# Recurrence stage of the decoder layer: ordering between the Activation, DVE and PE users of the projection PSUM banks

A Trainium2 kernel in raw Bass, reviewed for correctness before it was run.

## The reference

~~~python
import numpy as np
import jax
import jax.numpy as jnp
def _softmax(x, axis=-1):
    return jax.nn.softmax(x, axis=axis)
def _gelu(x):
    return jax.nn.gelu(x, approximate=True)
def _silu(x):
    return jax.nn.silu(x)
def _sigmoid(x):
    return jax.nn.sigmoid(x)
def _layernorm(x, axis=-1, eps=1e-05):
    m = jnp.mean(x, axis=axis, keepdims=True)
    v = jnp.var(x, axis=axis, keepdims=True)
    return (x - m) / jnp.sqrt(v + eps)
def _scatter_add(tgt, idx, src, axis=0):
    return tgt.at[idx].add(src)
def _segment_sum(src, seg, n):
    return jax.ops.segment_sum(src, seg, n)
kernel_name = 'mk_decoder_postln_d1_seqx_r4_6a3bc6'
def setup_inputs(seed: int=0):
    np.random.seed(seed)
    _w = jnp.asarray
    def _rec_inputs():
        import jax
        import jax.numpy as jnp
        _rk = jax.random.key(seed)
        x = -0.0002928 + 1 * jax.random.normal(jax.random.fold_in(_rk, 1), (64, 128, 256), jnp.float32)
        _lenS = 128 - jax.random.randint(jax.random.fold_in(_rk, 7), (64,), 0, max(1, 128 // 4) + 1, jnp.int32)
        _lenS2 = 128 - jax.random.randint(jax.random.fold_in(_rk, 8), (64,), 0, max(1, 128 // 4) + 1, jnp.int32)
        _ctx_1024P = jax.random.normal(jax.random.fold_in(_rk, 11), (64, 16, 256), jnp.float32)
        _ctx_1024c = jax.random.dirichlet(jax.random.fold_in(_rk, 511), 0.3 * jnp.ones((16,), jnp.float32), (64, 128))
        _ctx_1024t = jnp.einsum('bsk,bkd->bsd', _ctx_1024c, _ctx_1024P)
        _ctx_1024t = _ctx_1024t * jax.lax.rsqrt(jnp.mean(jnp.square(_ctx_1024t)) + 1e-12) * 0.953939
        ctx_1024 = -1.39393e-06 + 0.999914 * (_ctx_1024t + 0.3 * jax.random.normal(jax.random.fold_in(_rk, 611), (64, 128, 256), jnp.float32))
        return (x, ctx_1024)
    x, ctx_1024 = _rec_inputs()
    def _L0_attn_setup():
        import jax, jax.numpy as jnp
        import numpy as np
        B, S, D, H = (4, 512, 256, 16)
        HD = D // H
        LB = 0.0
        EPS = 1e-05
        key = jax.random.key(seed)
        ks = jax.random.split(key, 8)
        s = 1.0 / np.sqrt(D)
        W = lambda k: jax.random.normal(k, (D, D), jnp.float32) * s
        return {'x': jax.random.normal(ks[0], (B, S, D), jnp.float32), 'Wq': W(ks[1]), 'Wk': W(ks[2]), 'Wv': W(ks[3]), 'Wf': W(ks[4]), 'bf': jnp.zeros((D,), jnp.float32), 'Wg': W(ks[5]), 'Wout': W(ks[6]), 'gamma': jnp.ones((D,), jnp.float32), 'beta': jnp.zeros((D,), jnp.float32)}
    _L0_attn_all = _L0_attn_setup()
    _L0_attn_in = {k: v for k, v in _L0_attn_all.items() if k in ('Wq', 'Wk', 'Wv', 'Wf', 'bf', 'Wg', 'Wout', 'gamma', 'beta')}
    del _L0_attn_all
    def _L0_xattn_setup():
        import jax, jax.numpy as jnp
        import numpy as np
        import math
        EMBED_DIM = 256
        NUM_HEADS = 16
        HEAD_DIM = EMBED_DIM // NUM_HEADS
        SCALE = math.sqrt(HEAD_DIM)
        key = jax.random.key(seed)
        ks = jax.random.split(key, 12)
        B, S, D = (2, 512, EMBED_DIM)
        s = 1.0 / math.sqrt(D)
        return {'query': jax.random.normal(ks[0], (B, S, D), jnp.float32), 'key': jax.random.normal(ks[1], (B, S, D), jnp.float32), 'value': jax.random.normal(ks[2], (B, S, D), jnp.float32), 'Wq': jax.random.normal(ks[3], (D, D), jnp.float32) * s, 'bq': jax.random.normal(ks[4], (D,), jnp.float32) * 0.01, 'Wk': jax.random.normal(ks[5], (D, D), jnp.float32) * s, 'bk': jax.random.normal(ks[6], (D,), jnp.float32) * 0.01, 'Wv': jax.random.normal(ks[7], (D, D), jnp.float32) * s, 'bv': jax.random.normal(ks[8], (D,), jnp.float32) * 0.01, 'Wo': jax.random.normal(ks[9], (D, D), jnp.float32) * s, 'bo': jax.random.normal(ks[10], (D,), jnp.float32) * 0.01}
    _L0_xattn_all = _L0_xattn_setup()
    _L0_xattn_in = {k: v for k, v in _L0_xattn_all.items() if k in ('Wq', 'bq', 'Wk', 'bk', 'Wv', 'bv', 'Wo', 'bo')}
    del _L0_xattn_all
    def _L0_ffn_setup():
        import jax, jax.numpy as jnp
        import numpy as np
        BLOCK = 32
        W_BITS = 4
        ACT_BITS = 16
        def act_qdq(x):
            qmax = 2.0 ** (ACT_BITS - 1) - 1.0
            scale = jnp.maximum(jnp.max(jnp.abs(x)) / qmax, 1e-12)
            return jnp.clip(jnp.round(x / scale), -qmax - 1.0, qmax) * scale
        def fixed_qdq_u16(x):
            scale = 1.0 / 65536.0
            return jnp.clip(jnp.round(x / scale), 0.0, 65535.0) * scale
        def lpbq_dequant(w):
            O, I = w.shape
            qmax = 2.0 ** (W_BITS - 1) - 1.0
            wb = w.reshape(O, I // BLOCK, BLOCK)
            s = jnp.maximum(jnp.max(jnp.abs(wb), axis=-1, keepdims=True) / qmax, 1e-12)
            wq = jnp.clip(jnp.round(wb / s), -qmax - 1.0, qmax) * s
            return wq.reshape(O, I)
        key = jax.random.key(seed)
        k1, k2, k3, k4 = jax.random.split(key, 4)
        B, S, H, I = (2, 1024, 256, 768)
        x = jax.random.normal(k1, (B, S, H), jnp.float32)
        w_gate = jax.random.normal(k2, (I, H), jnp.float32) * 0.02
        w_up = jax.random.normal(k3, (I, H), jnp.float32) * 0.02
        w_down = jax.random.normal(k4, (H, I), jnp.float32) * 0.02
        return {'x': x, 'w_gate': w_gate, 'w_up': w_up, 'w_down': w_down}
    _L0_ffn_all = _L0_ffn_setup()
    _L0_ffn_in = {k: v for k, v in _L0_ffn_all.items() if k in ('w_gate', 'w_up', 'w_down')}
    del _L0_ffn_all
    return {'x': x, 'ctx_1024': ctx_1024, 'L0_attn_Wq': _L0_attn_in['Wq'], 'L0_attn_Wk': _L0_attn_in['Wk'], 'L0_attn_Wv': _L0_attn_in['Wv'], 'L0_attn_Wf': _L0_attn_in['Wf'], 'L0_attn_bf': _L0_attn_in['bf'], 'L0_attn_Wg': _L0_attn_in['Wg'], 'L0_attn_Wout': _L0_attn_in['Wout'], 'L0_attn_gamma': _L0_attn_in['gamma'], 'L0_attn_beta': _L0_attn_in['beta'], 'L0_xattn_Wq': _L0_xattn_in['Wq'], 'L0_xattn_bq': _L0_xattn_in['bq'], 'L0_xattn_Wk': _L0_xattn_in['Wk'], 'L0_xattn_bk': _L0_xattn_in['bk'], 'L0_xattn_Wv': _L0_xattn_in['Wv'], 'L0_xattn_bv': _L0_xattn_in['bv'], 'L0_xattn_Wo': _L0_xattn_in['Wo'], 'L0_xattn_bo': _L0_xattn_in['bo'], 'L0_ffn_w_gate': _L0_ffn_in['w_gate'], 'L0_ffn_w_up': _L0_ffn_in['w_up'], 'L0_ffn_w_down': _L0_ffn_in['w_down']}
def reference(x, ctx_1024, L0_attn_Wq, L0_attn_Wk, L0_attn_Wv, L0_attn_Wf, L0_attn_bf, L0_attn_Wg, L0_attn_Wout, L0_attn_gamma, L0_attn_beta, L0_xattn_Wq, L0_xattn_bq, L0_xattn_Wk, L0_xattn_bk, L0_xattn_Wv, L0_xattn_bv, L0_xattn_Wo, L0_xattn_bo, L0_ffn_w_gate, L0_ffn_w_up, L0_ffn_w_down):
    import jax
    import jax.numpy as jnp
    def _L0_attn_ref(x, Wq, Wk, Wv, Wf, bf, Wg, Wout, gamma, beta):
        import jax, jax.numpy as jnp
        import numpy as np
        B, S, D, H = (4, 512, 256, 16)
        HD = D // H
        LB = 0.0
        EPS = 1e-05
        b, s, d = x.shape
        q = (x @ Wq).reshape(b, s, H, HD)
        k = (x @ Wk).reshape(b, s, H, HD)
        v = (x @ Wv).reshape(b, s, H, HD)
        fg = jax.nn.sigmoid(x @ Wf + bf).reshape(b, s, H, HD)
        fg = LB + (1.0 - LB) * fg
        qs, ks_, vs, gs = (jnp.moveaxis(t, 1, 0) for t in (q, k, v, fg))
        def step(state, inp):
            qt, kt, vt, gt = inp
            state = state * gt[..., None] + vt[..., None] * kt[..., None, :]
            out_t = jnp.einsum('bhij,bhj->bhi', state, qt)
            return (state, out_t)
        state0 = jnp.zeros((b, H, HD, HD), x.dtype)
        _, outs = jax.lax.scan(step, state0, (qs, ks_, vs, gs))
        out = jnp.moveaxis(outs, 0, 1).reshape(b, s, d)
        mu = out.mean(-1, keepdims=True)
        var = out.var(-1, keepdims=True)
        out = (out - mu) * jax.lax.rsqrt(var + EPS) * gamma + beta
        out = out * jax.nn.silu(x @ Wg)
        return out @ Wout
    def _L0_xattn_ref(query, key, value, Wq, bq, Wk, bk, Wv, bv, Wo, bo):
        import jax, jax.numpy as jnp
        import numpy as np
        import math
        EMBED_DIM = 256
        NUM_HEADS = 16
        HEAD_DIM = EMBED_DIM // NUM_HEADS
        SCALE = math.sqrt(HEAD_DIM)
        B, S, D = query.shape
        H, Hd = (NUM_HEADS, HEAD_DIM)
        def proj(x, W, b):
            return (x @ W.T + b).reshape(B, S, H, Hd).transpose(0, 2, 1, 3)
        Q = proj(query, Wq, bq)
        K = proj(key, Wk, bk)
        V = proj(value, Wv, bv)
        scores = jnp.einsum('bhqd,bhkd->bhqk', Q, K) / SCALE
        attn = jax.nn.softmax(scores, axis=-1)
        out = jnp.einsum('bhqk,bhkd->bhqd', attn, V)
        out = out.transpose(0, 2, 1, 3).reshape(B, S, D)
        return out @ Wo.T + bo
    def _L0_ffn_ref(x, w_gate, w_up, w_down):
        import jax, jax.numpy as jnp
        import numpy as np
        BLOCK = 32
        W_BITS = 4
        ACT_BITS = 16
        def act_qdq(x):
            qmax = 2.0 ** (ACT_BITS - 1) - 1.0
            scale = jnp.maximum(jnp.max(jnp.abs(x)) / qmax, 1e-12)
            return jnp.clip(jnp.round(x / scale), -qmax - 1.0, qmax) * scale
        def fixed_qdq_u16(x):
            scale = 1.0 / 65536.0
            return jnp.clip(jnp.round(x / scale), 0.0, 65535.0) * scale
        def lpbq_dequant(w):
            O, I = w.shape
            qmax = 2.0 ** (W_BITS - 1) - 1.0
            wb = w.reshape(O, I // BLOCK, BLOCK)
            s = jnp.maximum(jnp.max(jnp.abs(wb), axis=-1, keepdims=True) / qmax, 1e-12)
            wq = jnp.clip(jnp.round(wb / s), -qmax - 1.0, qmax) * s
            return wq.reshape(O, I)
        x = act_qdq(x)
        up = act_qdq(x @ lpbq_dequant(w_up).T)
        gate = act_qdq(x @ lpbq_dequant(w_gate).T)
        sig = fixed_qdq_u16(jax.nn.sigmoid(gate))
        gate = act_qdq(gate * sig)
        o = act_qdq(gate * up)
        return o @ lpbq_dequant(w_down).T
    x = _layernorm(x + _L0_attn_ref(x, L0_attn_Wq, L0_attn_Wk, L0_attn_Wv, L0_attn_Wf, L0_attn_bf, L0_attn_Wg, L0_attn_Wout, L0_attn_gamma, L0_attn_beta), axis=-1)
    x = _layernorm(x + _L0_xattn_ref(x, ctx_1024, ctx_1024, L0_xattn_Wq, L0_xattn_bq, L0_xattn_Wk, L0_xattn_bk, L0_xattn_Wv, L0_xattn_bv, L0_xattn_Wo, L0_xattn_bo), axis=-1)
    x = _layernorm(x + _L0_ffn_ref(x, L0_ffn_w_gate, L0_ffn_w_up, L0_ffn_w_down), axis=-1)
    return x
_drawn_inputs = setup_inputs
def setup_inputs(seed=0):
    import zlib
    import numpy as np
    out = dict(_drawn_inputs(seed))
    spreads = {'L0_attn_bf': (0.0, 0.497), 'L0_attn_gamma': (1.0, 0.2), 'L0_attn_beta': (0.0, 0.1)}
    factors = {'L0_xattn_bq': 27.777, 'L0_xattn_bk': 64.0, 'L0_xattn_bv': 6.8, 'L0_xattn_bo': 6.248}
    for name, (base, spread) in spreads.items():
        noise = np.random.default_rng([zlib.crc32(name.encode()), seed]).standard_normal(out[name].shape)
        drawn = base * np.exp(spread * noise) if base else spread * noise
        out[name] = jnp.asarray(drawn.astype(out[name].dtype))
    for name, factor in factors.items():
        out[name] = (out[name] * factor).astype(out[name].dtype)
    return out
~~~

## The kernel before

This version failed with a data race:

~~~text
PsumBankConflict: PSUM bank conflict (core 0): Activation READ(rec_f1) and the earlier DVE READ(rec_f1) both use PSUM bank 1, partitions 0-31, and nothing orders them: the earlier instruction is DVE instruction #74 and engine Activation is only synchronized with DVE instructions through #73. Two engines may not access one 2048-byte PSUM bank within the same 32-partition quadrant at the same time, reads included and whether or not their bytes overlap (here partitions 0-127 on DVE and 0-127 on Activation): the bank is one single-ported RAM per partition and the hardware does not arbitrate. On trn2 the NEFF runs to completion and NRT reports TRAINIUM_NC_ERROR_TYPE_PSUM_COLLISION (NRT_EXEC_COMPLETED_WITH_ERR, code 1004), a colliding read can return corrupted data and a colliding Activation or DVE write is mostly dropped; measured for every pairing of a PE write, an Activation read or write and a DVE read or write in one block, clean across quadrants and across banks. Order the two with a semaphore wait, or put them on different banks. (neuron-cc's scheduler fences such pairs, in a pass concourse does not run; Tile serializes the accesses to each PSUM bank.)
[cut]
~~~

Parts that the change does not touch are left out, as marked.

~~~python
from contextlib import ExitStack
import concourse.bass as bass
from concourse import mybir
ALU = mybir.AluOpType
ACT = mybir.ActivationFunctionType
AX = mybir.AxisListType
F32 = mybir.dt.float32
F16 = mybir.dt.float16
BF16 = mybir.dt.bfloat16
I16 = mybir.dt.int16
U16 = mybir.dt.uint16
RMAX = bass.bass_isa.ReduceOp.max
P = 128
B, S, D = 64, 128, 256
H, HD = 16, 16
KC = D // P
HALF = 2
HH = H // HALF
FF = 768
FC = FF // P
QBLOCK = 32
EPS = 1e-5
MAGIC = 12582912.0
MAGIC16 = 192.0
QMAX = 32767.0
TINY = 1e-12
SIG_TOP = 65535.0 / 65536.0
# ... lines 28 to 41 left out
def setup_block(nc, t, w):
    with ExitStack() as ctx:
        def sb(name, shape, dt=F32):
            return ctx.enter_context(nc.sbuf_tensor(name, shape, dt))
        def sem(name):
            return ctx.enter_context(nc.semaphore(name))
        XW = ["xq", "xk", "xv", "xo"]
# ... lines 49 to 51 left out
        NB_U, NB_D = D // QBLOCK, FF // QBLOCK
# ... lines 53 to 61 left out
        tps = [ctx.enter_context(nc.psum_tensor(f"setup_ps{i}", [P, 512], F32)) for i in range(2)]
# ... lines 63 to 69 left out
        NT = 16 // 4 + 2 * FC * KC // 4 + KC * FC // 4
        with nc.Block() as block:
# ... lines 72 to 97 left out
            def _(dve):
                V = nc.vector
# ... lines 100 to 144 left out
                    return tps[(n - 1) % 2]
                for i in range(4):
                    src = bank()
                    V.tensor_copy(t["w_x"][:, i].rearrange("p k o -> p (k o)"), src[:]).then_inc(taken, 1)
                for hi, lo in ([(t["w_uh"], t["w_ul"])] * (2 * FC * KC // 4) + [(t["w_dh"], t["w_dl"])] * (KC * FC // 4)):
                    src = bank()
                    g = n - 5 if hi is t["w_uh"] else n - 5 - 2 * FC * KC // 4
                    h_, l_ = hi[:, g * 512:(g + 1) * 512], lo[:, g * 512:(g + 1) * 512]
                    c.did(V.tensor_copy(h_, src[:]))
                    c.wait()
                    V.tensor_tensor(l_, src[:], h_, ALU.subtract).then_inc(taken, 1)
                dve.wait_ge(row_made, 1)
                c.did(V.tensor_copy(cdt[:], tps[0][0:1, 0:D]))
                c.wait()
                dve.sem_inc(quantised, 1)
                dve.wait_ge(row_made, 2)
                V.tensor_copy(t["top_d"][:], tps[1][:, 0:D]).then_inc(taken, 1)
            @block.tensor
            def _(pe):
                T = nc.tensor
                ident = t["ident"]
                pe.wait_ge(quantised, 1)
                n = 0
                def four(parts):
                    nonlocal n
                    if n >= 2:
                        pe.wait_ge(taken, n - 1)
                    for j, src in enumerate(parts):
                        m = T.transpose(tps[n % 2][:, j * P:(j + 1) * P], src, ident[:])
                    m.then_inc(turned, 1)
                    n += 1
                for i in range(4):
                    four([raw[:, i, oc, kc * P:(kc + 1) * P] for kc in range(KC) for oc in range(KC)])
                up = [rawf[:, a, c_, kc * P:(kc + 1) * P] for kc in range(KC) for a in range(2) for c_ in range(FC)]
                for g in range(len(up) // 4):
                    four(up[4 * g:4 * g + 4])
                dn = [rawd[:, oc, c_ * P:(c_ + 1) * P] for c_ in range(FC) for oc in range(KC)]
                for g in range(len(dn) // 4):
                    four(dn[4 * g:4 * g + 4])
                pe.wait_ge(taken, NT)
                for oc in range(KC):
                    m = T.transpose(tps[0][0:1, oc * P:(oc + 1) * P], cdm[:, oc:oc + 1], ident[:])
                m.then_inc(row_made, 1)
                pe.wait_ge(quantised, 2)
                T.matmul(tps[1][:, 0:D], ones[:], cdt[:], start=True, stop=True).then_inc(row_made, 1)
def recurrence_block(nc, t, x_d, o_d):
    NP = B // 2
    NC = 4
    CH = P // NC
    NR = 4
    SUB = CH // NR
    FLOOR = -18.0
    NE = 3 + NR
    EXPS = NR + NE - 1
    TAKES = 7
    with ExitStack() as ctx:
        def sb(name, shape, dt=F32):
            return ctx.enter_context(nc.sbuf_tensor(name, shape, dt))
        def sem(name):
            return ctx.enter_context(nc.semaphore(name))
        def bank(name):
            return ctx.enter_context(nc.psum_tensor(name, [P, 512], F32))
        until = sb("rec_until", [P, P])
        marks = sb("rec_marks", [P, NR + 3, P])
        sums_of = sb("rec_sums_of", [P, NE, P], F16)
        parity = sb("rec_parity", [P, 2])
        eights = sb("rec_eights", [P, P // SUB])
        sixteens = sb("rec_sixteens", [P, HH])
        hidden = sb("rec_hidden", [P, NR])
        ones_row = sb("rec_ones_row", [1, P])
        ones_col = sb("rec_ones_col", [P, 1])
        xs = sb("rec_x", [P, 2, 2, D])
        xT = sb("rec_xT", [P, KC, 2 * P])
        kT = sb("rec_kT", [P, 2, KC, 2 * P])
        qm = sb("rec_qm", [P, 2, KC, 2, 2 * P])
        v = sb("rec_v", [P, 2, 2 * D])
        zc = sb("rec_z", [P, 2 * D])
        ez = sb("rec_ez", [P, 2 * D])
        nl = sb("rec_nl", [P, 2 * D])
        nh = sb("rec_nh", [P, 2 * D], F16)
        nlo = sb("rec_nlo", [P, 2 * D], F16)
        spare = t["x2"].rearrange("p b d -> p (b d)")
        cut = [0, 2 * (EXPS - NR) * 2 * D, 2 * EXPS * 2 * D, 2 * EXPS * 2 * D + 2 * H * P]
        e = spare[:, cut[0]:cut[1]].rearrange("p (s k n) -> p s k n", s=2, k=EXPS - NR)
        um = spare[:, cut[1]:cut[2]].rearrange("p (s r n) -> p s r n", s=2, r=NR)
        mt = spare[:, cut[2]:cut[3]].rearrange("p (b h n) -> p b h n", b=2, h=H)
        wa = sb("rec_wa", [P, 2, 2 * D])
        tmp = sb("rec_tmp", [P, 2 * H, NR + 2, HD])
        o = sb("rec_o", [P, 2, 2 * D])
        F = [bank("rec_f0"), bank("rec_f1")]
        E = [bank("rec_e0"), bank("rec_e1")]
        M = [bank("rec_m0"), bank("rec_m1")]
        O = [bank("rec_o0"), bank("rec_o1")]
        loaded = [sem(f"rec_loaded{i}") for i in range(2)]
        stored = [sem(f"rec_stored{i}") for i in range(2)]
        names = """marked consts consts_ready x_made xT_ready vf_made v_ready z_ready ez_ready lg_ready n_ready q_made q_ready
            k_made k_ready e_made e_ready w_ready mt_made mt_ready o_made o_taken added out_ready seen""".split()
        q = {n: sem("rec_" + n) for n in names}
        def steps(eng, step):
            step(0, 0, 0, True, False)
            with eng.Fori(0, (NP - 2) // 2) as j:
                for u in range(2):
                    step(2 * j + 1 + u, (1 + u) % 2, j + u, True, True)
            step(NP - 1, 1, (NP - 2) // 2, True, True)
            step(NP, 0, NP // 2, False, True)
        def rows(j):
            return slice(CH * j, CH * (j + 1))
        def taken_after(k):
            return TAKES + min(k, 5) + (2 if k > 5 else 0)
        with nc.Block() as block:
            @block.sync
            def _(sp):
                def load(pair, slot):
                    sp.dma_start(xs[:, slot], x_d[bass.ds(2 * pair, 2)].rearrange("b t d -> t b d")).then_inc(loaded[slot], 16)
                def store(pair, slot):
                    sp.wait_ge(q["out_ready"], pair + 1)
                    sp.dma_start(o_d[bass.ds(2 * pair, 2)].rearrange("b t d -> t b d"),
                                 o[:, slot].rearrange("p (b d) -> p b d", b=2)).then_inc(stored[slot], 16)
                for s in range(2):
                    sp.sem_inc(stored[s], 16)
                load(0, 0)
                load(1, 1)
                with sp.Fori(0, NP // 2 - 1) as j:
                    for u in range(2):
                        sp.wait_ge(q["x_made"], 2 * j + u + 1)
                        load(2 * j + 2 + u, u)
                        store(2 * j + u, u)
                store(NP - 2, 0)
                store(NP - 1, 1)
                for s in range(2):
                    sp.wait_ge(stored[s], 16 + 8 * NP)
            @block.gpsimd
            def _(pool):
                G = nc.gpsimd
                G.memset(until[:], 1.0).then_inc(q["marked"], 1)
                G.memset(marks[:], 1.0).then_inc(q["marked"], 1)
                pool.wait_ge(q["marked"], 2)
                def keep(out, pattern, base):
                    G.affine_select(out=out, in_=out, compare_op=ALU.is_ge, fill=0.0, base=base, pattern=pattern,
                                    channel_multiplier=-1).then_inc(q["marked"], 1)
                keep(until[:], [[1, P]], 0)
                for r in range(NR):
                    keep(marks[:, r].rearrange("p (c w) -> p c w", c=NC), [[CH, NC], [0, CH]], SUB * r + SUB // 2 - 1)
                keep(marks[:, NR].rearrange("p (c w) -> p c w", w=SUB), [[SUB, P // SUB], [0, SUB]], SUB // 2 - 1)
                keep(marks[:, NR + 1].rearrange("p (c w) -> p c w", c=2), [[2 * CH, 2], [0, 2 * CH]], CH - 1)
                keep(marks[:, NR + 2], [[0, P]], 2 * CH - 1)
            @block.tensor
            def _(pe):
                T = nc.tensor
                ident = t["ident"]
                wr = t["w_rec"]
                def turn(p, s, before):
                    pe.wait_ge(loaded[s], 16 * (before + 1))
                    wait_if(pe, q["k_ready"], p)
                    for kc in range(KC):
                        for b in range(2):
                            m = T.transpose(F[0][:, (2 * kc + b) * P:(2 * kc + b + 1) * P],
                                            xs[:, s, b, kc * P:(kc + 1) * P], ident[:])
                    m.then_inc(q["x_made"], 1)
                def value_gate(p, b):
                    if b == 0:
                        wait_if(pe, q["q_ready"], 2 * p)
                    pe.wait_ge(q["xT_ready"], p + 1)
                    bank_ = F[1 - b]
                    for kc in range(KC):
                        T.matmul(bank_[:], xT[:, kc, b * P:(b + 1) * P], wr[:, kc, 2:4].rearrange("p a d -> p (a d)"),
                                 start=(kc == 0), stop=False)
                    T.matmul(bank_[:, D:], ones_row[:], t["bf_row"][:], start=False, stop=True).then_inc(q["vf_made"], 1)
                def across(p, i, bank_, b, done):
                    pe.wait_ge(q["v_ready"], 2 * p + b + 1)
                    pe.wait_ge(q["z_ready"], 2 * p + b + 1)
                    for oc in range(KC):
                        for kc in range(KC):
                            m = T.matmul(bank_[:, oc * 2 * P:(oc + 1) * 2 * P], wr[:, kc, i, oc * P:(oc + 1) * P],
                                         xT[:, kc], start=(kc == 0), stop=(kc == KC - 1))
                    m.then_inc(done, 1)
                def scores(n, s, b, d):
                    if b == 0 and d == 0:
                        pe.wait_ge(q["q_ready"], 2 * n + 2)
                        pe.wait_ge(q["k_ready"], n + 1)
                    wait_if(pe, q["mt_ready"], 8 * n + 4 * b + 2 * d)
                    toks = slice(b * P, (b + 1) * P)
                    for oc in range(KC):
                        for u in range(2):
                            r = rows(2 * d + u)
                            m = T.matmul(M[u][:, oc * 2 * P:(oc + 1) * 2 * P].rearrange("p (m n) -> p m n", m=2),
                                         kT[r, s, oc, toks], qm[r, s, oc, :, toks], start=True, stop=True)
                            if oc == KC - 1:
                                m.then_inc(q["mt_made"], 1)
                def exponents(p, s, k):
                    if k == 0:
                        pe.wait_ge(q["consts_ready"], 1)
                        pe.wait_ge(q["n_ready"], 2 * p + 2)
                        wait_if(pe, q["e_ready"], EXPS * p - 1)
                    else:
                        wait_if(pe, q["e_ready"], EXPS * p + (0 if k == 1 else NR + k - 2))
                    bank_ = E[(s + k) % 2]
                    for half_ in (nh, nlo):
                        m = T.matmul(bank_[:], sums_of[:, k], half_[:], start=(half_ is nh), stop=(half_ is nlo))
                    m.then_inc(q["e_made"], 1)
                def inside(n, s, b, g):
                    k = 2 * b + g
                    if k == 0:
                        pe.wait_ge(q["w_ready"], 2 + 2 * n + 2)
                    if g == 0:
                        pe.wait_ge(q["mt_ready"], 8 * n + 4 * b + 4)
                    pe.wait_ge(q["o_taken"], TAKES * n + taken_after(k - 2 + 1) if k >= 2 else TAKES * n + 5 + k * 2)
                    pe.sem_inc(q["seen"], 1)
                    for h in range(HH):
                        for c in range(NC):
                            hd = HH * g + h
                            m = T.matmul(O[k % 2][rows(c), h * NR * HD:(h + 1) * NR * HD].rearrange("p (r i) -> p r i", r=NR),
                                         mt[rows(c), b, hd, rows(c)],
                                         e[rows(c), s, 0:NR, b * D + hd * HD:b * D + (hd + 1) * HD], start=True, stop=True)
                    m.then_inc(q["o_made"], 1)
                def before_half(n):
                    pe.wait_ge(q["o_taken"], TAKES * n + taken_after(3))
                    pe.sem_inc(q["seen"], 1)
                    for b in range(2):
                        for hd in range(H):
                            at = slice(b * D + hd * HD, b * D + (hd + 1) * HD)
                            m = T.matmul(O[0][2 * CH:, at], mt[0:2 * CH, b, hd, 2 * CH:], wa[0:2 * CH, 1, at], start=True, stop=True)
                    m.then_inc(q["o_made"], 1)
                def before_quarter(n):
                    pe.wait_ge(q["o_taken"], TAKES * n + taken_after(4))
                    pe.sem_inc(q["seen"], 1)
                    for b in range(2):
                        for hd in range(H):
                            at = slice(b * D + hd * HD, b * D + (hd + 1) * HD)
                            for c in (0, 2):
                                m = T.matmul(O[1][rows(c + 1), at], mt[rows(c), b, hd, rows(c + 1)], wa[rows(c), 0, at],
                                             start=True, stop=True)
                    m.then_inc(q["o_made"], 1)
                def step(p, s, before, front, back):
                    n, so = p - 1, 1 - s
                    if front:
                        turn(p, s, before)
                    if back:
                        scores(n, so, 0, 0)
                    if front:
                        value_gate(p, 0)
                    if back:
                        scores(n, so, 0, 1)
                    if front:
                        value_gate(p, 1)
                    if back:
                        scores(n, so, 1, 0)
                    if front:
                        across(p, 0, F[1], 0, q["q_made"])
                    if back:
                        scores(n, so, 1, 1)
                    if front:
                        across(p, 1, F[0], 1, q["k_made"])
                    for k in range(6):
                        if back:
                            if k < 4:
                                inside(n, so, k // 2, k % 2)
                            elif k == 4:
                                before_half(n)
                            else:
                                before_quarter(n)
                        if front:
                            exponents(p, s, k)
                    if front:
                        exponents(p, s, 6)
                steps(pe, step)
            @block.scalar
            def _(act):
                A = nc.scalar
                A.preload_act_table_set("natural_log_exp_and_others")
                def step(p, s, before, front, back):
                    if not front:
                        return
                    act.wait_ge(q["x_made"], p + 1)
                    A.activation(xT.rearrange("p k n -> p (k n)"), F[0][:], ACT.Copy).then_inc(q["xT_ready"], 1)
                    act.wait_ge(q["w_ready"], 2 * p) if not isinstance(p, int) or p else None
                    for b in range(2):
                        act.wait_ge(q["vf_made"], 2 * p + b + 1)
                        A.activation(v[:, s, b * D:(b + 1) * D], F[1 - b][:, 0:D], ACT.Copy).then_inc(q["v_ready"], 1)
                    act.wait_ge(q["z_ready"], 2 * p + 2)
                    A.activation(ez[:], zc[:], ACT.Exp, scale=-1.0).then_inc(q["ez_ready"], 1)
                    act.wait_ge(q["ez_ready"], p + 1)
                    wait_if(act, q["n_ready"], 2 * p)
                    A.activation(nl[:], ez[:], ACT.Ln, bias=ones_col[:]).then_inc(q["lg_ready"], 1)
                    act.wait_ge(q["q_made"], p + 1)
                    for m in range(2):
                        A.activation(qm[:, s, :, m], F[1].rearrange("p (k n) -> p k n", k=KC), ACT.Copy,
                                     scale=parity[:, m:m + 1]).then_inc(q["q_ready"], 1)
                    act.wait_ge(q["k_made"], p + 1)
                    A.activation(kT[:, s].rearrange("p k n -> p (k n)"), F[0][:], ACT.Copy).then_inc(q["k_ready"], 1)
                    act.wait_ge(q["o_taken"], TAKES * p if not isinstance(p, int) or p else TAKES)
                    act.wait_ge(q["e_made"], NE * p + 1)
                    for r in range(NR):
                        A.activation(um[:, s, r], E[s][:], ACT.Exp, bias=hidden[:, r:r + 1]).then_inc(q["e_ready"], 1)
                    for k in range(1, NE):
                        act.wait_ge(q["e_made"], NE * p + k + 1)
                        A.activation(e[:, s, k - 1], E[(s + k) % 2][:], ACT.Exp).then_inc(q["e_ready"], 1)
                act.wait_ge(q["consts_ready"], 1)
                steps(act, step)
            @block.vector
            def _(dve):
                V = nc.vector
                c = Chain(dve, q["consts"])
                ident = t["ident"]
                dve.sem_inc(q["w_ready"], 2)
                dve.sem_inc(q["o_taken"], TAKES)
                c.did(V.memset(ones_row[:], 1.0))
                c.did(V.memset(ones_col[:], 1.0))
                c.did(V.memset(tmp[:, :, NR:], 0.0))
                c.did(V.memset(sums_of[:], 0.0))
                c.did(V.tensor_reduce(sixteens[:], ident.rearrange("p (n w) -> p n w", w=HD), AX.X, ALU.add))
                c.did(V.tensor_reduce(eights[:], ident.rearrange("p (n w) -> p n w", w=SUB), AX.X, ALU.add))
                c.wait()
                c.did(V.tensor_reduce(parity[:], sixteens.rearrange("p (n m) -> p m n", m=2), AX.X, ALU.add))
                c.did(V.tensor_reduce(hidden[:], eights.rearrange("p (n r) -> p r n", r=NR), AX.X, ALU.add))
                c.wait()
                c.did(V.tensor_scalar(hidden[:], hidden[:], -1.0, 300.0, ALU.add, ALU.mult))
                dve.wait_ge(q["marked"], 2 + 1 + NR + 3)
                c.did(V.tensor_tensor(sums_of[:, 0], marks[:, NR], until[:], ALU.subtract))
                for r in range(NR):
                    upto = slice(0, SUB * (r + 1))
                    c.did(V.tensor_tensor(sums_of[:, 1 + r].rearrange("p (c w) -> p c w", c=NC)[:, :, upto],
                                          until.rearrange("p (c w) -> p c w", c=NC)[:, :, upto],
                                          marks[:, r].rearrange("p (c w) -> p c w", c=NC)[:, :, upto], ALU.subtract))
                for k, w in ((NR + 1, CH), (NR + 2, 2 * CH)):
                    parts = [x_.rearrange("p (c m w) -> p c m w", m=2, w=w)
                             for x_ in (sums_of[:, k], until[:], marks[:, k])]
                    c.did(V.tensor_tensor(parts[0][:, :, 0], parts[1][:, :, 0], parts[2][:, :, 0], ALU.subtract))
                    c.did(V.tensor_tensor(parts[0][:, :, 1], parts[2][:, :, 1], parts[1][:, :, 1], ALU.subtract))
                c.wait()
                dve.sem_inc(q["consts_ready"], 1)
                def scores_out(n, b, d):
                    for u in range(2):
                        j = 2 * d + u
                        dve.wait_ge(q["mt_made"], 8 * n + 4 * b + 2 * d + u + 1)
                        V.tensor_tensor(mt[:, b].rearrange("p (a j m) n -> p j a m n", a=KC, m=2)[:, j],
                                        M[u].rearrange("p (a m n) -> p a m n", a=KC, m=2),
                                        until[:].unsqueeze(1).unsqueeze(1).to_broadcast([P, KC, 2, P]),
                                        ALU.mult).then_inc(q["mt_ready"], 1)
                def floor(p, b):
                    if b == 0:
                        wait_if(dve, q["ez_ready"], p)
                    dve.wait_ge(q["vf_made"], 2 * p + b + 1)
                    V.tensor_scalar(zc[:, b * D:(b + 1) * D], F[1 - b][:, D:], FLOOR, None, ALU.max).then_inc(q["z_ready"], 1)
                def split(p):
                    dve.wait_ge(q["lg_ready"], p + 1)
                    wait_if(dve, q["e_made"], NE * p)
                    V.tensor_copy(nh[:], nl[:]).then_inc(q["n_ready"], 1)
                    dve.wait_ge(q["n_ready"], 2 * p + 1)
                    V.tensor_tensor(nlo[:], nl[:], nh[:], ALU.subtract).then_inc(q["n_ready"], 1)
                def weighted(n, s, part):
                    if part == 0:
                        dve.wait_ge(q["e_ready"], EXPS * (n + 1))
                    out = e[:, s, 0:NR] if part == 0 else wa[:]
                    src = e[:, s, 0:NR] if part == 0 else e[:, s, NR:]
                    V.tensor_tensor(out, src, v[:, s].unsqueeze(1).to_broadcast([P, out.shape[1], 2 * D]),
                                    ALU.mult).then_inc(q["w_ready"], 1)
                def inside_out(n, s, k):
                    dve.wait_ge(q["o_made"], 6 * n + k + 1)
                    if k == 0:
                        wait_if(dve, q["added"], 2 * n)
                    V.tensor_tensor(tmp[:, k * HH:(k + 1) * HH, 0:NR], O[k % 2].rearrange("p (h r i) -> p h r i", r=NR, i=HD),
                                    um[:, s, :, k * HH * HD:(k + 1) * HH * HD].rearrange("p r (h i) -> p h r i", i=HD),
                                    ALU.mult).then_inc(q["o_taken"], 1)
                def half_out(n, s):
                    dve.wait_ge(q["o_made"], 6 * n + 5)
                    V.tensor_tensor(tmp[2 * CH:, :, NR], O[0][2 * CH:].rearrange("p (h i) -> p h i", i=HD),
                                    e[2 * CH:, s, NR + 1].rearrange("p (h i) -> p h i", i=HD), ALU.mult).then_inc(q["o_taken"], 1)
                def quarter_out(n, s):
                    dve.wait_ge(q["o_made"], 6 * n + 6)
                    for j in (1, 3):
                        V.tensor_tensor(tmp[rows(j), :, NR + 1], O[1][rows(j)].rearrange("p (h i) -> p h i", i=HD),
                                        e[rows(j), s, NR].rearrange("p (h i) -> p h i", i=HD), ALU.mult).then_inc(q["o_taken"], 1)
                def total(n, s, before):
                    dve.wait_ge(q["o_taken"], TAKES + TAKES * (n + 1))
                    V.tensor_tensor(tmp[:, :, 0:3], tmp[:, :, 0:3], tmp[:, :, 3:6], ALU.add).then_inc(q["added"], 1)
                    out = o[:, s].rearrange("p (h i) -> p h i", i=HD)
                    dve.wait_ge(stored[s], 16 * (before + 1))
                    dve.wait_ge(q["added"], 2 * n + 1)
                    V.tensor_tensor(out, tmp[:, :, 0], tmp[:, :, 1], ALU.add).then_inc(q["added"], 1)
                    dve.wait_ge(q["added"], 2 * n + 2)
                    V.tensor_tensor(out, out, tmp[:, :, 2], ALU.add).then_inc(q["out_ready"], 1)
                def step(p, s, before, front, back):
                    n, so = p - 1, 1 - s
                    if back:
                        scores_out(n, 0, 0)
                    if front:
                        floor(p, 0)
                    if back:
                        scores_out(n, 0, 1)
                    if front:
                        floor(p, 1)
                    if back:
                        weighted(n, so, 0)
                        scores_out(n, 1, 0)
                        weighted(n, so, 1)
                        scores_out(n, 1, 1)
                    if front:
                        split(p)
                    if back:
                        for k in range(4):
                            inside_out(n, so, k)
                        half_out(n, so)
                        quarter_out(n, so)
                        total(n, so, before if so == 1 else before - 1)
                steps(dve, step)
def attention_block(nc, t, x_d, ctx_d, o_d):
    NP = B // 2
    CR = 2
    NV, NG = 4, 2
    with ExitStack() as ctx:
        def sb(name, shape, dt=F32):
            return ctx.enter_context(nc.sbuf_tensor(name, shape, dt))
        def sem(name):
            return ctx.enter_context(nc.semaphore(name))
        def bank(name):
            return ctx.enter_context(nc.psum_tensor(name, [P, 512], F32))
        xs = sb("att_x", [P, 2, 2, D])
        cs = sb("att_ctx", [P, 2, 2, D])
        os_ = sb("att_o", [P, 2, 2, D])
        xT = sb("att_xT", [P, KC, 2 * P])
        cT = sb("att_cT", [P, KC, 2 * P])
        on = sb("att_on", [P, 2, D])
        ogb = sb("att_ogb", [P, KC, 2 * P])
        th = sb("att_tanh", [P, KC * 2 * P])
        sg = sb("att_silu", [P, KC * 2 * P])
        yT = sb("att_yT", [P, KC, 2 * P])
        res1 = sb("att_res1", [P, 2, D])
        x1 = sb("att_x1", [P, 2, D])
        x1b = sb("att_x1b", [P, 2, 2, D])
        x1T = sb("att_x1T", [P, KC, 2 * P])
        kT = sb("att_kT", [P, 2, KC, 2 * P])
        qT = sb("att_qT", [P, KC, 2 * P])
        qm = sb("att_qm", [P, 2, KC, 2, HH, P])
        st_o = sb("st_o", [P, 2, 6])
        mv_o = sb("mv_o", [P, 2, 2])
        rs_o = sb("rs_o", [P, 2])
        st_1 = sb("st_1", [P, 2, 6])
        mv_1 = sb("mv_1", [P, 2, 2])
        rs_1 = sb("rs_1", [P, 2])
        st_2 = sb("st_2", [P, 6])
        mv_2 = sb("mv_2", [P, 2])
        rs_2 = sb("rs_2", [P, 1])
        mneg = sb("mneg", [P, H])
        mT = sb("mT", [P, P], BF16)
        e = sb("att_e", [P, 2, 512])
        rc = sb("att_rc", [P, H])
        att = sb("att_att", [P, D])
        attT = sb("att_attT", [P, KC, P])
        res2 = sb("att_res2", [P, D])
        F0, F1, F2, BA = bank("bank_f0"), bank("bank_f1"), bank("bank_f2"), bank("bank_a")
        SB = [bank("bank_s0"), bank("bank_s1")]
        TB = [bank("bank_t0"), bank("bank_t1")]
        F2H = F2[:, 0:64].bitcast(BF16)
        BAV = BA[:, 0:H * (HD + 1)].rearrange("p (h c) -> p h c", h=H)
# ... lines 600 to 614 left out
        with nc.Block() as block:
# ... lines 616 to 628 left out
            def _(pe):
                T = nc.tensor
# ... lines 631 to 749 left out
            def _(act):
                A = nc.scalar
# ... lines 752 to 812 left out
            def _(dve):
                V = nc.vector
                dve.sem_inc(q["s_taken"], CR)
                dve.sem_inc(q["res2_ready"], 1)
                KF, KA = 5, 6
# ... lines 818 to 914 left out
            def _(pool):
                G = nc.gpsimd
# ... lines 917 to 941 left out
def feedforward_block(nc, t, g_d, u_d, out_d):
    TOK = 512
    NT = B * S // TOK
    BT = TOK // S
    HC = FC // 2
    NG = 2 * NT
    W = HC * TOK
    I_MULT = 65536.0
    with ExitStack() as ctx:
        def sb(name, shape, dt=F32):
            return ctx.enter_context(nc.sbuf_tensor(name, shape, dt))
        def sem(name):
            return ctx.enter_context(nc.semaphore(name))
# ... lines 955 to 962 left out
        xq = early.enter_context(nc.sbuf_tensor("ff_xq", [P, NT, 2, KC, TOK], F16))
# ... lines 964 to 966 left out
        banks = [ctx.enter_context(nc.psum_tensor(f"ff_bank{i}", [P, 512], F32)) for i in range(6)]
        turnb = [ctx.enter_context(nc.psum_tensor(f"ff_turn{i}", [P, 1024], F16)) for i in range(2)]
# ... lines 969 to 976 left out
        with ExitStack() as c1:
            xi = c1.enter_context(nc.sbuf_tensor("s1_whole", [P, 2, BT * D], I16))
            xh = c1.enter_context(nc.sbuf_tensor("s1_high", [P, 2, BT * D], F16))
            xl = c1.enter_context(nc.sbuf_tensor("s1_low", [P, 2, BT * D], F16))
            q = {n: c1.enter_context(nc.semaphore("s1_" + n)) for n in
                 "part all vchain whole high low turned kept made maxed".split()}
            with nc.Block() as block:
                @block.vector
                def _(dve):
                    V = nc.vector
# ... lines 987 to 1047 left out
                def _(pe):
                    T = nc.tensor
# ... lines 1050 to 1074 left out
                def _(act):
                    A = nc.scalar
# ... lines 1077 to 1094 left out
        def middle_sweep(name, a, scratch, pre):
            with ExitStack() as c2:
                def sb2(nm, shape, dt=F32):
                    return c2.enter_context(nc.sbuf_tensor(name + nm, shape, dt))
# ... lines 1099 to 1102 left out
                q = {n_: c2.enter_context(nc.semaphore(name + n_)) for n_ in
                     "made rounded sourced fixed prod maxed chain part all seen".split()}
                loaded, stored = ([c2.enter_context(nc.semaphore(f"{name}{n_}{i}")) for i in range(2)]
                                  for n_ in ("loaded", "stored"))
                with nc.Block() as block:
# ... lines 1108 to 1115 left out
                    def _(act):
                        A = nc.scalar
# ... lines 1118 to 1138 left out
                    def _(pool):
                        G = nc.gpsimd
# ... lines 1141 to 1153 left out
                    def _(dve):
                        V = nc.vector
# ... lines 1156 to 1228 left out
        with ExitStack() as c4:
            def sb4(nm, shape, dt=F32):
                return c4.enter_context(nc.sbuf_tensor("s4_" + nm, shape, dt))
            WT = FC * TOK
# ... lines 1233 to 1242 left out
            q = {n_: c4.enter_context(nc.semaphore("s4_" + n_)) for n_ in
                 "whole high low made scaled added var rstd shift outs chain".split()}
            loaded, stored = ([c4.enter_context(nc.semaphore(f"s4_{n_}{i}")) for i in range(2)]
                              for n_ in ("loaded", "stored"))
            halves = (slice(0, WT // 2), slice(WT // 2, WT))
            with nc.Block() as block:
# ... lines 1249 to 1272 left out
                def _(act):
                    A = nc.scalar
# ... lines 1275 to 1295 left out
                def _(pe):
                    T = nc.tensor
# ... lines 1298 to 1316 left out
                def _(pool):
                    G = nc.gpsimd
# ... lines 1319 to 1330 left out
                def _(dve):
                    V = nc.vector
                    dve.sem_inc(q["scaled"], 4)
                    dve.sem_inc(q["low"], 4)
                    PER = 2 * BT
# ... lines 1336 to 1381 left out
def decoder_layer(nc, x_d, ctx_d, w, out_d):
    with ExitStack() as ctx:
        def sb(name, shape, dt=F32):
            return ctx.enter_context(nc.sbuf_tensor(name, shape, dt))
        NT = B * S // 512
        stats_seen = ctx.enter_context(nc.semaphore("stats_seen"))
        o_d = nc.dram_tensor("rec_scratch", (B, S, D), F32).ap()
        g_d = nc.dram_tensor("gate_scratch", (NT, P, FC * 512), F32).ap()
        u_d = nc.dram_tensor("product_scratch", (NT, P, FC * 512), F32).ap()
# ... lines 1391 to 1398 left out
        with ExitStack() as early:
            def se(name, shape, dt=F32):
                return early.enter_context(nc.sbuf_tensor(name, shape, dt))
# ... lines 1402 to 1416 left out
NAMES = {
# ... lines 1418 to 1423 left out
def kernel(**inputs):
# ... lines 1425 to 1429 left out
    for short, name in {"x": "x", "ctx": "ctx_1024", **NAMES}.items():
        a = np.ascontiguousarray(inputs[name])
        arrays[f"in_{short}"] = a
        aps[short] = nc.dram_tensor(f"in_{short}", a.shape, mybir.dt.from_np(a.dtype), kind="ExternalInput").ap()
    out = nc.dram_tensor("out_0", (B, S, D), F32, kind="ExternalOutput").ap()
# ... lines 1435 to 1438 left out
~~~

## The change

The value and forget-gate projections of one sequence of a pair share a PSUM bank. DVE clips the gate half into `zc`, and Activation copies the value half into `v`. The change makes Activation start its copy only after DVE has finished with that bank, by waiting on `z_ready` instead of `vf_made`. `v_ready` then stands for both readers, so the PE needs only that wait before `across` overwrites the bank, and the later separate `z_ready` wait before the exponential is dropped.

~~~diff
--- before.py
+++ after.py
@@ -311,9 +311,8 @@
                                  start=(kc == 0), stop=False)
                     T.matmul(bank_[:, D:], ones_row[:], t["bf_row"][:], start=False, stop=True).then_inc(q["vf_made"], 1)
                 def across(p, i, bank_, b, done):
                     pe.wait_ge(q["v_ready"], 2 * p + b + 1)
-                    pe.wait_ge(q["z_ready"], 2 * p + b + 1)
                     for oc in range(KC):
                         for kc in range(KC):
                             m = T.matmul(bank_[:, oc * 2 * P:(oc + 1) * 2 * P], wr[:, kc, i, oc * P:(oc + 1) * P],
                                          xT[:, kc], start=(kc == 0), stop=(kc == KC - 1))
@@ -418,11 +417,10 @@
                     act.wait_ge(q["x_made"], p + 1)
                     A.activation(xT.rearrange("p k n -> p (k n)"), F[0][:], ACT.Copy).then_inc(q["xT_ready"], 1)
                     act.wait_ge(q["w_ready"], 2 * p) if not isinstance(p, int) or p else None
                     for b in range(2):
-                        act.wait_ge(q["vf_made"], 2 * p + b + 1)
+                        act.wait_ge(q["z_ready"], 2 * p + b + 1)
                         A.activation(v[:, s, b * D:(b + 1) * D], F[1 - b][:, 0:D], ACT.Copy).then_inc(q["v_ready"], 1)
-                    act.wait_ge(q["z_ready"], 2 * p + 2)
                     A.activation(ez[:], zc[:], ACT.Exp, scale=-1.0).then_inc(q["ez_ready"], 1)
                     act.wait_ge(q["ez_ready"], p + 1)
                     wait_if(act, q["n_ready"], 2 * p)
                     A.activation(nl[:], ez[:], ACT.Ln, bias=ones_col[:]).then_inc(q["lg_ready"], 1)
~~~

## The check

The check is the build for the chip, then a run in the instruction-level simulator with its race detector on. The run must end, and the outputs must be finite and agree with the reference within bounds. The ways it can end:

A. it passes
B. a data race: two accesses to the same memory (SBUF, PSUM or DRAM) that nothing orders, a PSUM bank conflict among them
C. a semaphore race: a wait that different increments can meet, or an increment or clear that is not ordered with a wait and can change what the wait sees
D. deadlock or hang: instructions wait on each other for ever, whether the build finds the cycle, the simulator stops, or the run times out
E. NaN or inf turns up in an output or on the way
F. wrong values: finite, but they differ from the reference by more than the check allows
G. a read of memory that was never written or still holds another tile's data, or an access out of bounds
H. the build refuses the kernel: no space, an operand or instruction that the hardware rules do not allow, or a check of the builder such as low-precision accumulation
I. the chip stops the program with an error

## The review, before the run

**Changed area, banks F0 and F1.** The Trainium skill ("PSUM — Partial Sum Buffer") says two engines may not touch one bank and quadrant at once, reads included.
- `value_gate(p, b)` writes `F[1-b]`, and `floor(p, b)` on DVE reads it after `vf_made >= 2p+b+1`.
- Activation now reads it after `act.wait_ge(q["z_ready"], 2 * p + b + 1)`, so DVE and Activation are ordered.
- `across` overwrites the bank after `v_ready >= 2p+b+1`. That increment follows Activation's wait on `z_ready`, so dropping the PE's own wait is safe by transitivity.
- `zc` is complete before `Exp`, because the b=1 wait is already `2p+2`.
- `turn` waits for `k_ready >= p` and `value_gate(p,0)` for `q_ready >= 2p`, so the next trip is covered.
- No new cycle appears: `floor(p,0)` needs only `ez_ready >= p` and earlier PE work.

**Other banks.**
- E: `exponents` waits `EXPS*p-1`, `EXPS*p`, then `EXPS*p+NR+k-2`. With EXPS=10 each value is the last Activation read of that bank. Safe.
- M: `scores` waits `mt_ready >= 8n+4b+2d`, and only DVE reads. The two row tiles use different banks. Safe.
- O: `o_taken` starts at 7 and gains 7 per pair (4+1+2). The waits `7n+5`, `7n+7` and `taken_after` match the last reader. Row tile c writes only quadrant c in `inside`. Safe.

**SBUF reuse.**
- `v`: `w_ready >= 2p` means pair p-2 is finished. Safe.
- `e` and `um`: `o_taken >= 7p` also means pair p-2. Safe.
- `mt` and `wa`: DVE rewrites them only after `quarter_out` waited for `o_made >= 6n+6`. Safe.
- `nh` and `nlo`: `e_made >= 7p`. Safe.
- The `spare` carve needs 14336 of 16384 floats.
- Constants: `marked` reaches 2+1+4+3=10, as waited. `ones_row` reaches the PE through `consts_ready` and `xT_ready`.

**Output slots, the least trusted place.** `total` waits `dve.wait_ge(stored[s], 16 * (before + 1))`, with `before` meant to count earlier stores in that slot. Each `stored` starts at 16 and gains 16 per store. The call is `total(n, so, before if so == 1 else before - 1)`.

In `steps`, `before` is j+u, which is p//2. This fits `loaded`: at p=2, s=0, before=1, the wait is 32, the second load of slot 0. `total` handles n=p-1 in the other slot:
- p=2j+1: n=2j, so=0, with j earlier stores. The right argument is `before`=j, but the code passes j-1.
- p=2j+2: n=2j+1, so=1, with j earlier stores. The right argument is `before-1`=j, but the code passes j+1.

The condition is therefore inverted. With numbers:
- p=1: `total(0, 0, -1)` waits `stored[0] >= 0` and passes. Store 0 goes out.
- p=2: `total(1, 1, 1)` waits `stored[1] >= 32`, while `stored[1]` holds only the initial 16.

The only source of the next 16 is `store(1, 1)`. SP holds it behind `sp.wait_ge(q["out_ready"], pair + 1)`, which is `out_ready >= 2`. The second `out_ready` increment is the last instruction of `total(1, ...)`, after the blocked wait. DVE and SP wait on each other.

The PE then stalls in `scores(2, …, 0, 1)` on `mt_ready`, and Activation on `z_ready`. The earlier version stopped at p=0 and never reached this point.

For slot 0 the same inversion is too weak: n=2 would wait for only 16.

**Numerics up to there.** The floor of -18 over a four-token half-block bounds the exponents near 72, which is finite in fp32. Masked entries get a bias of -300.

Later blocks are mostly not shown and are not reached.

Chances: A 4%, B 8%, C 3%, D 79%, E 1%, F 2%, G 1%, H 1%, I 1%.
Forecast: D

## The result

The version deadlocked.

~~~text
DeadlockException: Deadlock detected!
simulate(): machine quiescent with 34 timeline(s) still parked — deadlock:
  core 0 I-1752: parked on SemWait { wait: SyncWait { sync_type: semaphore, id: 119, ant_name: Some("rec_z_ready"), wait_mode: sem_ge_reg, wait_value: None, wait_reg: Some("Activation_tmp_1749") }, receive_overhead_ns: 8 }
  core 0 I-1754: parked on DeviceAcquire { device: Engine { engine: Activation, component: WAIT_STAGE }, role: OTHER, parts: DeviceParts { mask: 65535, mode: 0 } }
  core 0 I-2138: parked on SemWait { wait: SyncWait { sync_type: semaphore, id: 111, ant_name: Some("rec_stored1"), wait_mode: sem_ge_reg, wait_value: None, wait_reg: Some("DVE_tmp_2135") }, receive_overhead_ns: 11 }
  core 0 I-2248: parked on SemWait { wait: SyncWait { sync_type: semaphore, id: 96, ant_name: Some("barrier_Pool_Activation_PE_DVE_SP_gather"), wait_mode: sem_ge_imm, wait_value: Some(4), wait_reg: None }, receive_overhead_ns: 8 }
  core 0 I-434: parked on DeviceAcquire { device: Engine { engine: PE, component: WAIT_STAGE }, role: OTHER, parts: DeviceParts { mask: 65535, mode: 0 } }
  core 0 I-434: parked on SemWait { wait: SyncWait { sync_type: semaphore, id: 131, ant_name: Some("rec_mt_ready"), wait_mode: sem_ge_reg, wait_value: None, wait_reg: Some("PE_tmp_431") }, receive_overhead_ns: 29 }
  core 0 I-435: parked on DeviceAcquire { device: Engine { engine: PE, component: WAIT_STAGE }, role: OTHER, parts: DeviceParts { mask: 65535, mode: 0 } }
  core 0 I-436: parked on DeviceAcquire { device: Engine { engine: PE, component: WAIT_STAGE }, role: OTHER, parts: DeviceParts { mask: 65535, mode: 0 } }
  core 0 I-437: parked on DeviceAcquire { device: Engine { engine: PE, component: WAIT_STAGE }, role: OTHER, parts: DeviceParts { mask: 65535, mode: 0 } }
  core 0 I-439: parked on DeviceAcquire { device: Engine { engine: PE, component: WAIT_STAGE }, role: OTHER, parts: DeviceParts { mask: 65535, mode: 0 } }
  core 0 I-440: parked on DeviceAcquire { device: Engine { engine: PE, component: WAIT_STAGE }, role: OTHER, parts: DeviceParts { mask: 65535, mode: 0 } }
  core 0 I-441: parked on DeviceAcquire { device: Engine { engine: PE, component: WAIT_STAGE }, role: OTHER, parts: DeviceParts { mask: 65535, mode: 0 } }
  core 0 I-443: parked on DeviceAcquire { device: Engine { engine: PE, component: WAIT_STAGE }, role: OTHER, parts: DeviceParts { mask: 65535, mode: 0 } }
[cut]
~~~

## The repair

A later version passed the same check. Against the failing version:

~~~diff
--- before.py
+++ after.py
@@ -538,19 +538,19 @@
                         weighted(n, so, 1)
                         scores_out(n, 1, 1)
                     if front:
                         split(p)
                     if back:
                         for k in range(4):
                             inside_out(n, so, k)
                         half_out(n, so)
                         quarter_out(n, so)
-                        total(n, so, before if so == 1 else before - 1)
+                        total(n, so, before - so)
                 steps(dve, step)
 def attention_block(nc, t, x_d, ctx_d, o_d):
     NP = B // 2
     CR = 2
     NV, NG = 4, 2
     with ExitStack() as ctx:
         def sb(name, shape, dt=F32):
             return ctx.enter_context(nc.sbuf_tensor(name, shape, dt))
         def sem(name):
~~~

## Why

**Where the fault is.** It is in the DVE step, which the change left alone: `total(n, s, before)` waits with `dve.wait_ge(stored[s], 16 * (before + 1))` and is called as `total(n, so, before if so == 1 else before - 1)`. Each `stored` semaphore starts at 16 (`sp.sem_inc(stored[s], 16)`) and gains 16 per store. So `before` must equal the number of stores of that slot that come ahead of pair n.

**What the call passes.** `steps` runs pair n = p - 1 in slot `so = 1 - s`, with `before` equal to j+u.

| Step | Pair, slot | Earlier stores | Passed | Wait | Needed |
|---|---|---|---|---|---|
| p=2j+1 | 2j, slot 0 | j | j-1 | 16j | 16j+16 |
| p=2j+2 | 2j+1, slot 1 | j | j+1 | 16j+32 | 16j+16 |

The subtraction sits on the wrong slot. Slot 0 waits for one store too few, and slot 1 for one too many.

**Code order on DVE.** In `total`, the wait on `stored[s]` stands before the last `V.tensor_tensor`, which carries `.then_inc(q["out_ready"], 1)`.

**Code order on SP.** In loop trip j=0, SP runs `load(2,0)`, `store(0,0)`, `load(3,1)`, `store(1,1)`. Inside `store`, `sp.wait_ge(q["out_ready"], pair + 1)` stands before the DMA that increments `stored[slot]`.

**Who waits for whom.**
1. At p=1, `total(0, 0, -1)` waits for 0, passes, and raises `out_ready` to 1. `store(0,0)` goes out.
2. At p=2, `total(1, 1, 1)` waits for `stored[1] >= 32`, while it holds 16.
3. The next 16 come only from `store(1,1)`, which waits for `out_ready >= 2`. That second increment lies behind DVE's wait, so neither engine can move.

This agrees with the park on `rec_stored1` through a DVE register.

**The other parked engines.** At p=3 the PE does `turn`, `scores(2,…,0,0)` and `value_gate(3,0)`. It then needs `mt_ready >= 18` for `scores(2,…,0,1)`, and only 16 were made. Activation copies `xT`, passes `w_ready >= 6`, and waits for `z_ready >= 7`, which needs `floor(3,0)`. Both wait for the stuck DVE. `rec_z_ready` heads the printed list and is the semaphore the change touched, but it is a symptom.

**The repair.** `total(n, so, before - so)` passes j for both slots, so each wait becomes 16j+16. The two steps after the loop fit as well: 15 earlier stores for pair 30 in slot 0 and 15 for pair 31 in slot 1. This cures the count. It also closes the slot 0 side, where n=2 would have waited for 16 instead of 32 (not run).

**What is unrelated.** The reviewed edits to the `z_ready` and `vf_made` waits did not cause the hang. The repair leaves them in place, and the repaired version passed, so they also settle the PSUM conflict. The faulty call was already in the earlier version, which the bank conflict ended first. That it would have hung by the same arithmetic is not run.

**Not settled.** The printed waits on the `rec_` semaphores have `wait_value: None`, so 32 and p=2 come from the count, not the tool. SP's own line is not among the printed ones; its wait follows from the code.

## On a chip

It would hang on a chip too: DVE would wait for a semaphore count that only a store behind its own progress can supply. This rests on the code and on the Trainium skill's page "Debugging Trainium Hangs", which lists an unsatisfiable set of semaphore waits as a cause of kernel hangs; no run on a chip is shown.

## The review in hindsight

The review was right, in cause and in letter. The deciding step was to leave the changed lines once they were closed and to put numbers into `total`'s wait: "p=2: `total(1, 1, 1)` waits `stored[1] >= 32`, while `stored[1]` holds only the initial 16." It then found the only source of the missing 16 and showed that source to lie behind the wait.

A useful cross-check was to establish first what `before` means. It fits the load side, where `turn` uses it for pair p. `total` reuses it for pair p-1 in the other slot, and that shift is where the subtraction went to the wrong slot.

The review also predicted the PE's stall on `mt_ready` and Activation's on `z_ready`, and both appear in the tool text.

"The earlier version stopped at p=0" was stated without its ground, but the numbers agree with it. The old code has the conflict in its first step, since there nothing orders the two reads after `vf_made`. The message names no trip, yet it has Activation synchronized through DVE instruction #73 and the conflict at #74; from p=1 on, two `scores_out` multiplies that Activation has not waited for would stand between. The forecast did not depend on it.

## What to carry to other kernels

When a data race is repaired, trace the unchanged code past the point where the earlier run stopped, because that run says nothing of what lies beyond it. In a software pipeline whose back half handles the previous item, recompute every slot count for that item and slot instead of reusing the front half's number. For each buffer slot, write initial value plus increments per trip against the wait for the first two trips of each parity. When many engines are parked, look for the wait whose supplier lies behind it, not for the semaphore that was edited last.
